# A change to a kernel

A Trainium2 kernel in raw Bass. Each change is traced through the code before it is run; then its result is given, and at the end why.

## The inputs

The reference program's inputs, by name, type and shape:

~~~text
x: float32 [8, 256, 128]
ctx_1024: float32 [8, 256, 128]
mask_BxSxS2_bf1: bool [8, 256, 256]
L0_attn_mem: float32 [64, 128]
L0_attn_wq: float32 [128, 128]
L0_attn_wk: float32 [128, 128]
L0_attn_wv: float32 [128, 128]
L0_attn_wo: float32 [128, 128]
L0_attn_w1: float32 [512, 128]
L0_attn_b1: float32 [512]
L0_attn_w2: float32 [128, 512]
L0_attn_b2: float32 [128]
L0_attn_lin1: float32 [128, 128]
L0_attn_lin2: float32 [128, 128]
L0_attn_alpha: float32 []
L0_attn_theta: float32 []
L0_xattn_wq: float32 [128, 128]
L0_xattn_bq: float32 [128]
L0_xattn_wk: float32 [128, 128]
L0_xattn_bk: float32 [128]
L0_xattn_wv: float32 [128, 128]
L0_xattn_bv: float32 [128]
L0_xattn_wo: float32 [128, 128]
L0_xattn_bo: float32 [128]
L0_ffn_router_w: float32 [8, 128]
L0_ffn_w1: float32 [8, 128, 512]
L0_ffn_w2: float32 [8, 512, 128]
L1_attn_W_Q: float32 [128, 128]
L1_attn_W_K: float32 [128, 128]
L1_attn_W_V: float32 [128, 128]
L1_xattn_igate_w: float32 [8, 384]
L1_xattn_igate_b: float32 [8]
L1_xattn_fgate_w: float32 [8, 384]
L1_xattn_fgate_b: float32 [8]
L1_xattn_out_w: float32 [128]
L1_ffn_gate_w: float32 [8, 128]
L1_ffn_gate_b: float32 [8]
L1_ffn_expert_w: float32 [8, 128, 128]
L1_ffn_expert_b: float32 [8, 128]
~~~

## The kernel

This version passes the check below. Parts that the changes do not touch are left out, as marked.

~~~python
from contextlib import ExitStack
import concourse.bass as bass
from concourse import mybir
F32 = mybir.dt.float32
BF16 = mybir.dt.bfloat16
U8 = mybir.dt.uint8
U32 = mybir.dt.uint32
ALU = mybir.AluOpType
ACT = mybir.ActivationFunctionType
AX = mybir.AxisListType
P = 128
B, S, D = 8, 256, 128
NB = 2
STEPS = B // NB
T = NB * S
# ... lines 16 to 23 left out
KB = P + WIN
# ... lines 25 to 33 left out
H2, DH2 = 8, 16
# ... lines 35 to 38 left out
TERMS = [(0, 0), (0, 1), (0, 2), (1, 0), (1, 1), (2, 0)]
class Signal:
    def __init__(self, sem, per=1, primed=0, extra=0):
        self.sem, self.per, self.primed, self.extra = sem, per, primed, extra
    def count(self, step):
        return self.per + (self.extra if is_first(step) else 0)
    def at(self, step, n=None):
        n = self.count(step) if n is None else n
        return self.sem, self.before(step)[1] + n
# ... lines 48 to 56 left out
class Chain:
    def __init__(self, eng, links, step):
        self.eng, self.links, self.step, self.n = eng, links, step, 0
    def link(self, ins, apart=None):
        self.n += 1
        ins.then_inc(self.links.sem, 1)
        if apart:
            wait_apart(self.eng, apart, *self.links.at(self.step, self.n))
        else:
            self.eng.wait_ge(*self.links.at(self.step, self.n))
    def mark(self, ins):
        self.n += 1
        ins.then_inc(self.links.sem, 1)
        return self.n
    def wait(self, n):
        self.eng.wait_ge(*self.links.at(self.step, n))
    def close(self):
        assert self.n == self.links.count(self.step), (self.links.sem, self.n)
def decoder_kernel(nc, a, out, parts_dram):
    with ExitStack() as ctx:
        def sb(name, shape, dt=F32, scope=ctx):
            return scope.enter_context(nc.sbuf_tensor(name, shape, dt))
        def signal(name, per=1, primed=0, extra=0):
            return Signal(ctx.enter_context(nc.semaphore(name)), per, primed, extra)
        bank = [ctx.enter_context(nc.psum_tensor(f"bank{i}", [P, 512], F32)) for i in range(8)]
# ... lines 82 to 145 left out
        NU = NB * QC
        MU_C = NB * H2
# ... lines 148 to 153 left out
        pTb_copied = signal("pTb_copied", NU, extra=1)
# ... lines 155 to 171 left out
        upd_pe = signal("upd_pe")
# ... lines 173 to 185 left out
        ctxT = sb("ctxT", [P, T], scope=stacks)
        def counted_on(old, per):
            return Signal(old.sem, per, primed=old.before(STEPS)[1])
        b_x_loaded = signal("b_x_loaded", 32)
        ctxT_loaded = signal("ctxT_loaded", 16)
        masks_loaded = signal("masks_loaded", 32)
# ... lines 192 to 196 left out
        lin1 = signal("lin1")
        lin_ready = signal("lin_ready")
        g_ready = signal("g_ready", 2)
        merged = signal("merged")
        merged_tr = signal("merged_tr")
# ... lines 202 to 210 left out
        kf_ready = signal("kf_ready")
# ... lines 212 to 214 left out
        k_saved = signal("k_saved", 16)
        q_saved = [signal(f"q_saved{j}", 16) for j in range(3)]
# ... lines 217 to 242 left out
        xt_m = counted_on(scores_a, NB)
# ... lines 244 to 249 left out
        slots_ready = counted_on(max_a, 1)
        x_twice = counted_on(exp_a, 1)
        scattered = signal("scattered", 16 * PAIRS)
        rows_loaded = [signal(f"rows_loaded{j}", 16) for j in range(2)]
        rows_tr = counted_on(norm_a, 2)
        rowsT_ready = counted_on(pT_a, 2)
        up_ready = signal("up_ready", 2 * FC)
        he_ready = signal("he_ready", 2 * FC)
        down_ready = signal("down_ready", 2)
        rows_out = counted_on(pTa_copied, 2)
# ... lines 260 to 267 stand in the diff
        rstd_1 = counted_on(mx_tr, 4)
        norm_1 = counted_on(neg_max_ready, 2 * NC)
        x_tr_1 = counted_on(sT_ready, 2)
        xt_1 = counted_on(exp_ready, 2)
        q_c = counted_on(pv_ready, 1)
        k_c = counted_on(o_copied, 1)
        v_c = counted_on(o_tr, 1)
# ... lines 275 to 279 left out
        var_5 = counted_on(o_tok_ready, 1)
        rstd_5 = counted_on(s_ready, 2)
        norm_5 = counted_on(r_scored, NC)
# ... lines 283 to 299 left out
        cs_ready = counted_on(ranks, MU_C)
        v2_ready = signal("v2_ready")
        MU = NB * H2
        DEEP = 3
        eu_ready = counted_on(k_copied, MU)
        decay_made = counted_on(v_copied, MU)
        decay_ready = signal("decay_ready", MU)
        c_ready = signal("c_ready", MU)
# ... lines 308 to 312 left out
        pooled_ready = counted_on(qk_ready, 1)
        rep_ready = counted_on(v_ready, 1)
        fl_ready = counted_on(q_copied, 1)
        fmax_ready = counted_on(oT_copied, 1)
        fe_ready = counted_on(vT_copied, 1)
        f_units = [(2 * cc + c, half) for cc in range(NC // 2) for half in range(2) for c in range(2)]
        FU = len(f_units)
        f_ready = signal("f_ready", FU)
        f_act = signal("f_act", FU)
        f_added = signal("f_added", FU // 2)
        out_saved = signal("out_saved", 16)
# ... lines 324 to 329 stand in the diff
        pool_c = counted_on(pred_a, 1)
        scope_a = ExitStack()
        xin = sb("xin", [P, NB, KW], scope=scope_a)
        xtok = sb("xtok", [P, NC + 1, P], scope=scope_a)
# ... lines 334 to 355 left out
        stage.close()
# ... lines 357 to 412 left out
        stage.close()
        stage = ExitStack()
        fb_row = sb("fb_row", [1, 1, E * P], scope=stage)
        fb_m = sb("fb_m", [1, E * P], BF16, scope=stage)
        stage.close()
# ... lines 418 to 424 stand in the diff
        Y = sb("Y", [P, NC, P], scope=scope_c)
        R = sb("R", [P, NC, P], scope=scope_c)
        mix_sum = sb("mix_sum", [P, NC, P], scope=scope_c)
        pair_rows = sb("pair_rows", [P, PAIRS, P], scope=scope_c)
        spot_i = sb("spot_i", [P, PAIRS], U32, scope=scope_c)
        pair_gate = sb("pair_gate", [P, PAIRS], scope=scope_c)
        bn = sb("bn", [P, NC, 6], scope=scope_c)
        mv = sb("mv", [P, NC, 2], scope=scope_c)
        log_var = sb("log_var", [P, NC], scope=scope_c)
        rstd = sb("rstd", [P, NC], scope=scope_c)
        bn_2 = sb("bn_2", [P, NC, 6], scope=scope_c)
        mv_2 = sb("mv_2", [P, NC, 2], scope=scope_c)
        log_var_2 = sb("log_var_2", [P, NC], scope=scope_c)
        rstd_2 = sb("rstd_2", [P, NC], scope=scope_c)
        c_ctxT = sb("c_ctxT", [P, T], scope=scope_c)
        ctx_tok = sb("ctx_tok", [P, NC, P], scope=scope_c)
        o5 = sb("o5", [P, NB, 2, S], scope=scope_c)
        o_tok = sb("o_tok", [P, NC, P], scope=scope_c)
        pooled_rep = sb("pooled_rep", [P, NB, P], scope=scope_c)
        fl = sb("fl", [P, NB, E], scope=scope_c)
        ftop = sb("ftop", [P, NB, 8], scope=scope_c)
        fe = sb("fe", [P, NB, E], scope=scope_c)
        fs = sb("fs", [P, 2, NB], scope=scope_c)
        fgate = sb("fgate", [P, NB, E], scope=scope_c)
# ... lines 449 to 453 left out
        stage.close()
# ... lines 455 to 461 left out
        gi, gf, gl, cs, ga, pm, gm = (hT[0:NB * H2, k, half * S:(half + 1) * S] for k in range(FC) for half in range(2) if (k, half) != (FC - 1, 1))
        pb2 = sb("pb2", [NB * H2, S], BF16, scope=stage)
        a_col = sb("a_col", [P, 2, NC, H2], scope=stage)
        em_col = sb("em_col", [P, 2, NC, H2], scope=stage)
        decay = sb("decay", [P, DEEP, S + P], scope=stage)
        cT = sb("cT", [P, 2, 4, S + P], scope=stage)
        den = sb("den", [P, NC, H2], scope=stage)
        hh = o_tok[:].rearrange("p c (h d) -> p c h d", d=DH2)
        hm = sb("hm", [P, 2, NC * H2], scope=stage)
        hrs = sb("hrs", [P, NC * H2], scope=stage)
        gl_act = cT[:].rearrange("p g j s -> p (g j s)")[:, 0:2048].rearrange("p (n f) -> p n f", n=4)
# ... lines 473 to 478 stand in the diff
        def chunks(i):
            return NC + (1 if is_first(i) else 0)
        def s_banks(u):
# ... lines 482 to 489 left out
        def c_bank(n):
            return bank[6 + n % 2]
# ... lines 492 to 531 left out
        def _(sp):
            for dst, src in first_w:
                sp.dma_start(dst, src).then_inc(first_loaded.sem, 16)
            def load_xin(i):
                sp.dma_start(xin[:, :, M:KW], a["xT"][:, bass.ds(i * T, T)].rearrange("d (b t) -> d b t", b=NB)).then_inc(xin_loaded.sem, 16)
            def load_xtok(i):
                sp.dma_start(xtok[:, 0:NC, :], a["x"].rearrange("b s d -> (b s) d")[bass.ds(i * T, T), :].rearrange("(c p) d -> p c d", p=P)).then_inc(xtok_loaded.sem, 16)
            load_xin(0)
            for dst, src in loads_w:
                sp.dma_start(dst, src).then_inc(load_w.sem, 16)
            load_xtok(0)
            sp.wait_ge(*sums_zero.at(0))
            for dst, src in late_w:
                sp.dma_start(dst, src).then_inc(late_loaded.sem, 16)
# ... lines 546 to 553 left out
            def load_x(i):
                rows_of = bass.ds(i * T, T)
                sp.dma_start(xT_in[:], a["xT"][:, rows_of]).then_inc(b_x_loaded.sem, 16)
                sp.dma_start(x_in[:], a["x"].rearrange("b s d -> (b s) d")[rows_of, :].rearrange("(c p) d -> p c d", p=P)).then_inc(b_x_loaded.sem, 16)
            def load_masks(i):
                rows_of = bass.ds(i * T, T)
                sp.dma_start(mask_q[:], a["mask_BxSxS2_bf1"].rearrange("b q k -> (b q) k")[rows_of, :].rearrange("(c p) k -> p c k", p=P)).then_inc(masks_loaded.sem, 16)
                sp.dma_start(mask_k[:], a["maskT"].rearrange("b k q -> (b k) q")[rows_of, :].rearrange("(c p) q -> p c q", p=P)).then_inc(masks_loaded.sem, 16)
            def load_ctxT(i):
                sp.dma_start(ctxT[:], a["ctxT"][:, bass.ds(i * T, T)]).then_inc(ctxT_loaded.sem, 16)
            def save_k(i):
                sp.wait_ge(*k_parts_ready.at(i))
                sp.dma_start(parts_dram[0].rearrange("j d t -> d j t"), k_parts[:]).then_inc(k_saved.sem, 16)
            def save_q(i):
                for j in range(3):
                    sp.wait_ge(*q_parts_ready.at(i, j + 1))
                    sp.dma_start(parts_dram[1, j], q_parts[:, j, :]).then_inc(q_saved[j].sem, 16)
            def stack_k(i):
                sp.wait_ge(*k_saved.at(i))
                for s in range(2):
                    for r, (_, part) in enumerate(TERMS):
                        lo = (2 * r + s) * DH1
                        sp.dma_start(k_stack[lo:lo + DH1, :, s, :], of_heads(0, part)[DH1 * s:DH1 * (s + 1)]).then_inc(k_stacked.sem, 16)
            def stack_q(i):
                for j in range(3):
                    sp.wait_ge(*q_saved[j].at(i))
                    for r in [r for r, term in enumerate(TERMS) if term[0] == j]:
# ... lines 581 to 605 left out
            sp.wait_ge(*x_twice.at(STEPS - 1))
            def load_rows(e):
                sp.dma_start(rows[0:ROWS, e % 2], expert_in[e * SLOTS:(e + 1) * SLOTS].rearrange("(t p) d -> p t d", p=ROWS)).then_inc(rows_loaded[e % 2].sem, 16)
            for e in range(2):
                load_rows(e)
            def load_ctx(i):
# ... lines 612 to 632 stand in the diff
                if i + 1 < STEPS:
                    sp.wait_ge(*pre_ready.at(i))
                    load_ctx(i + 1)
                    sp.wait_ge(*v2_ready.at(i))
                    load_ctx_tok(i + 1)
# ... lines 638 to 646 stand in the diff
        @block.gpsimd
        def _(pool):
            def select(made, tile, op, fill, base, pattern, channel):
                made.link(pool.affine_select(out=tile, in_=tile, compare_op=op, fill=fill, base=base,
                                             pattern=pattern, channel_multiplier=channel))
            made = Chain(pool, zeros_made, 0)
# ... lines 653 to 661 left out
            made.close()
# ... lines 663 to 675 left out
            made = Chain(pool, masks_made, 0)
# ... lines 677 to 686 left out
            made.close()
# ... lines 688 to 690 left out
            def split_k(i):
                pool.wait_ge(*kh_ready.at(i))
                pool_chain = Chain(pool, pool_b, i)
                pool_chain.link(pool.tensor_tensor(kr[:], kf[:], k_parts[:, 0, :], ALU.subtract), passed)
                pool_chain.link(pool.tensor_copy(k_parts[:, 1, :], kr[:]))
                pool.tensor_tensor(k_parts[:, 2, :], kr[:], k_parts[:, 1, :], ALU.subtract).then_inc(k_parts_ready.sem, 1)
                pool_chain.close()
            def masks(i):
                wait_apart(pool, passed, *masks_loaded.at(i))
                pool.tensor_scalar(add_q[:], mask_q[:], -1.0, -NEG, ALU.add, ALU.mult)
                pool.tensor_scalar(add_k[:], mask_k[:], -1.0, -NEG, ALU.add, ALU.mult).then_inc(masks_ready.sem, 1)
            def mix(i, following):
# ... lines 703 to 707 left out
                pool.tensor_tensor(vT_all[:, bass.ds(i * T, T)], Xm[:].rearrange("p c d -> p (c d)"), Xm[:].rearrange("p c d -> p (c d)"), ALU.add).then_inc(x_twice.sem, 1)
# ... lines 709 to 711 left out
                for n in range(PAIRS):
                    pool.indirect_dma_start(expert_in, bass.IndirectOffsetOnAxis(slot_i[:, n:n + 1], 0), Xm[:, n % NC, :], None).then_inc(scattered.sem, 16)
            split_k(0)
            masks(0)
            residual(0)
            pool.wait_ge(*slots_zero.at(0))
            with pool.Fori(0, STEPS - 1) as i:
# ... lines 719 to 725 stand in the diff
            def gather(i):
                wait_apart(pool, passed, *spots_ready.at(i))
                for b in range(NB):
                    for n in [j * NC + b * QC + c for j in range(2) for c in range(QC)]:
                        pool.indirect_dma_start(pair_rows[:, n, :], None, expert_out, bass.IndirectOffsetOnAxis(spot_i[:, n:n + 1], 0)).then_inc(gathered[b].sem, 16)
            def context_values(i):
# ... lines 732 to 734 left out
                pool.tensor_scalar(v2_aug[:, :, :, 0:DH2], ctx_tok[:].rearrange("p c (h d) -> p c h d", h=H2), float(DH2) ** -0.5, None, ALU.mult).then_inc(v2_ready.sem, 1)
# ... lines 736 to 755 left out
        def _(pe):
# ... lines 757 to 762 left out
            def swa_and_gradients(i):
# ... lines 764 to 788 left out
                def transposes(u):
# ... lines 790 to 792 left out
                    else:
                        pe.wait_ge(*pTa_copied.at(i, u))
                        pe.wait_ge(*pTb_copied.at(i, u))
# ... lines 796 to 804 left out
                def outputs(u):
                    b, c = units[u]
                    s = u % 2
                    pe.wait_ge(*pTb_copied.at(i, u + 1))
# ... lines 809 to 914 left out
            last.then_inc(upd_pe.sem, 1)
            def head(i, n):
                if n < FC:
                    if n == 0:
                        pe.wait_ge(*b_x_loaded.at(i))
                        pe.wait_ge(*kf_ready.at(i))
# ... lines 921 to 923 left out
                if n == 4:
                    pe.wait_ge(*hT_b.at(i))
                    pe.matmul(bank[1][:], w["L0_attn_lin1T"][:], vT_all[:, bass.ds(i * T, T)], start=True, stop=True).then_inc(lin1.sem, 1)
                if n == 5:
                    pe.wait_ge(*g_ready.at(i, 1))
# ... lines 929 to 934 left out
                if n == 7:
                    pe.wait_ge(*merged.at(i))
                    for c in range(NC):
                        last = pe.transpose(bank[1][:, c * P:(c + 1) * P], g1[:, c * P:(c + 1) * P], ident[:])
                    last.then_inc(merged_tr.sem, 1)
# ... lines 940 to 947 left out
            def keys(i):
                pe.wait_ge(*ctxT_loaded.at(i))
                pe.matmul(bank[1][:], w["L0_xattn_wkT"][:], ctxT[:], start=True, stop=True).then_inc(k_b.sem, 1)
# ... lines 951 to 1070 left out
            def experts():
# ... lines 1072 to 1091 left out
                def down(e):
                    pe.wait_ge(*he_ready.at(e))
                    for part in range(2):
                        if e > 0:
                            pe.wait_ge(*rows_out.at(e - 1, part + 1))
# ... lines 1097 to 1110 left out
            def first(i, n):
                par = i % 2
# ... lines 1113 to 1120 left out
                if n == 1:
# ... lines 1122 to 1124 left out
                    pe.matmul(bank[1][:], w["L1_attn_W_Q"][:], XT[:, par, :], start=True, stop=True).then_inc(q_c.sem, 1)
                    pe.matmul(bank[0][:], w["L1_attn_W_K"][:], XT[:, par, :], start=True, stop=True).then_inc(k_c.sem, 1)
# ... lines 1127 to 1159 left out
                if n == 6:
                    for c in range(NC):
                        pe.wait_ge(*norm_1.at(i, NC + c + 1))
                        last = pe.transpose(bank[0][:, c * P:(c + 1) * P], X[:, par, c, :], ident[:])
# ... lines 1164 to 1174 left out
            def gate_products(i, j):
                for b in range(NB):
                    src = XT[:, i % 2, b * S:(b + 1) * S] if j == 0 else c_ctxT[:, b * S:(b + 1) * S]
                    last = pe.matmul(bank[1][0:32 + NB * H2, 0:S], gates_w[:, b, j, :], src,
                                     start=(j == 1 and b == 0), stop=(j == 0 and b == NB - 1))
                return last
            def second(i, following):
                par = i % 2
                def decays(n):
                    if n >= 2:
                        pe.wait_ge(*decay_made.at(i, n - 1))
                    pe.matmul(e_bank(n)[:, 0:S], head_sel[:, n, :], neg_pm[:, par, :], start=True, stop=True).then_inc(eu_ready.sem, 1)
                def context_scores(n):
                    b, h = n // H2, n % H2
# ... lines 1189 to 1196 stand in the diff
                    pe.wait_ge(*c_ready.at(i, 4 * n + 4))
                    for c, lo, q0, width in ((0, 0, 0, S), (1, S, P, P)):
                        for j in range(4):
                            last = pe.matmul(bank[2 + b][32 * j:32 * j + 32, g * S + q0:g * S + q0 + width],
                                             v2_aug[:, b * QC + c, 4 * g + j, :], cT[:, g, j, lo:lo + width],
# ... lines 1202 to 1206 left out
                        for g in range(2):
                            last = pe.transpose(bank[2 + b][:, (c * 2 + g) * P:(c * 2 + g + 1) * P], o5[:, b, g, c * P:(c + 1) * P], ident[:])
                    last.then_inc(o5_tr.sem, 1)
# ... lines 1210 to 1218 stand in the diff
                    context_scores(n)
                    if n >= 5 and n % 4 == 1:
                        mixed(n // 4 - 1)
# ... lines 1222 to 1230 left out
                for b in range(NB):
                    for c in range(QC):
                        pe.wait_ge(*norm_4.at(i, b * QC + c + 1))
                        last = pe.transpose(bank[2 + b][:, c * P:(c + 1) * P], X[:, par, b * QC + c, :], ident[:])
                    last.then_inc(x_tr_4.sem, 1)
                for b in range(NB):
                    for c in range(QC):
                        last = pe.matmul(bank[7][:, b * P:(b + 1) * P], X[:, par, b * QC + c, :], ones[:], start=(c == 0), stop=(c == QC - 1))
                last.then_inc(pooled_ready.sem, 1)
                pe.wait_ge(*fb_ready.at(0))
                for n, (c, half) in enumerate(f_units):
# ... lines 1242 to 1269 left out
        def _(act):
            act.wait_ge(*mem_qk.at(0))
            act.copy(qT_mem[:], bank[1][:, 0:M]).then_inc(mem_q_done.sem, 1)
            def swa_and_gradients(i):
                nu = chunks(i)
                act.wait_ge(*qk_ready.at(i))
                act.copy(qT[:], bank[5][:]).then_inc(q_copied.sem, 1)
                for h in range(2, H0):
                    r = slice(DH0 * h, DH0 * h + DH0)
                    act.copy(kpad[r, h, :, M:KW], bank[6][r].rearrange("p (b t) -> p b t", b=NB)).then_inc(k_copied_too.sem, 1)
                act.wait_ge(*v_ready.at(i))
                for b in range(NB):
                    for j, n in enumerate([P, P, M]):
                        act.copy(vtok[0:n, b, j, :], v_banks[b][0:n, j * P:(j + 1) * P]).then_inc(v_copied.sem, 1)
# ... lines 1284 to 1301 left out
                for u, (b, c) in enumerate(units[:nu]):
# ... lines 1303 to 1309 left out
                    else:
                        act.copy(probsT_a[:, s], bank[3][:]).then_inc(pTa_copied.sem, 1)
# ... lines 1312 to 1320 left out
                act.copy(oT[:, 0:T], bank[7][:]).then_inc(oT_copied.sem, 1)
                if is_first(i):
                    act.copy(oT[:, T:T + M], bank[1][:, 0:M]).then_inc(oT_copied.sem, 1)
# ... lines 1324 to 1333 left out
                if is_first(i):
                    act.wait_ge(*swa_ready.at(i))
                    act.copy(vT_mem[:], bank[2][:, 0:M]).then_inc(vT_copied.sem, 1)
                act.wait_ge(*eT_tr.at(i))
                act.copy(etok[:, 0:NC, :], bank[7][:].rearrange("p (c d) -> p c d", c=NC)).then_inc(etok_copied.sem, 1)
                if is_first(i):
                    act.copy(etok[0:M, NC, :], bank[1][0:M, 0:P]).then_inc(etok_copied.sem, 1)
# ... lines 1341 to 1351 left out
            def head(i, n):
# ... lines 1353 to 1355 left out
                if n == 4:
                    act.wait_ge(*k_parts_ready.at(i))
                    act.wait_ge(*lin1.at(i))
                    act.activation(g1[:], bank[1][:], ACT.Tanh, scale=0.5).then_inc(g_ready.sem, 1)
                if n == 6:
                    act.wait_ge(*lin_ready.at(i))
                    act.activation(g2[:], bank[1][:], ACT.Tanh, scale=0.5).then_inc(g_ready.sem, 1)
# ... lines 1363 to 1368 left out
                if n == 8:
                    act.wait_ge(*x_tr_h.at(i))
                    act.copy(XT1[:], bank[1][:]).then_inc(xt_h.sem, 1)
            def keys(i):
                act.wait_ge(*k_b.at(i))
                act.activation(kf[:], bank[1][:], ACT.Identity, bias=x_bk[:, 0:1]).then_inc(kf_ready.sem, 1)
                act.wait_ge(*kf_ready.at(i))
                act.copy(k_parts[:, 0, :], kf[:]).then_inc(kh_ready.sem, 1)
# ... lines 1377 to 1384 left out
            def mix(i, following):
                def copy_outputs(b, half):
# ... lines 1387 to 1389 left out
                    act.copy(o_heads[:, 2 * half:2 * half + 2, :], bank[0][:].rearrange("p (g q) -> p g q", g=2)).then_inc(o_copied.sem, 1)
# ... lines 1391 to 1408 left out
                act.copy(o_T[:], bank[0][:]).then_inc(o_T_ready.sem, 1)
                roots(mv_m, log_var_m, recip_m, var_m, rstd_m, lambda s, n: s.at(i, n))
                for b in range(NB):
                    act.wait_ge(*x_tr_m.at(i, b + 1))
                    act.copy(XTm[:, b * S:(b + 1) * S], bank[7 - b][:, 0:S]).then_inc(xt_m.sem, 1)
# ... lines 1414 to 1428 left out
            def first(i, n):
                par = i % 2
                if n == 0:
                    root(mv, log_var, rstd, var_1, rstd_1, i, 0)
                if n == 1:
                    act.wait_ge(*x_tr_1.at(i, 1))
                    act.copy(XT[:, par, :], bank[0][:]).then_inc(xt_1.sem, 1)
                if n == 2:
                    act.wait_ge(*q_c.at(i))
                    act.copy(aq[:], bank[1][:]).then_inc(aq_ready.sem, 1)
                if n == 3:
                    act.wait_ge(*v_c.at(i))
                    act.copy(av[:], bank[1][:].rearrange("p (c d) -> p c d", c=NC)).then_inc(aq_ready.sem, 1)
# ... lines 1442 to 1450 left out
                if n == 5:
                    for b in range(NB):
                        act.wait_ge(*apT_ready.at(i, b + 1))
                        act.copy(apT[:, b, :], bank[b][:, 0:3 * P]).then_inc(apT_copied.sem, 1)
                if n == 6:
                    root(mv, log_var, rstd, var_1, rstd_1, i, 1)
# ... lines 1457 to 1463 stand in the diff
                    act.activation(gl[:], cs[:], ACT.Ln, bias=1.0).then_inc(ln_ready.sem, 1)
                if n == 9:
                    act.wait_ge(*cols_ready.at(i))
                    act.copy(a_col[:, par].rearrange("p (b c) h -> p c b h", b=NB), cols[:, 0]).then_inc(a_col_ready.sem, 1)
            cols = bank[0][:, 0:2 * NC * H2].rearrange("p (n c b h) -> p n c b h", n=2, c=QC, b=NB)
            def second(i, following):
                par = i % 2
                def copy_mixed(b):
                    act.wait_ge(*pv2_ready.at(i, 2 * b + 2))
                    act.copy(o5[:, b], bank[2 + b][:].rearrange("p (g q) -> p g q", g=2)).then_inc(o5_copied.sem, 1)
                if i > 0:
                    act.preload_act_table_set(LOG_EXP)
                act.activation(em_col[:, par].rearrange("p (b c) h -> p c b h", b=NB), cols[:, 1], ACT.Exp, scale=-1.0).then_inc(em_col_ready.sem, 1)
                act.wait_ge(*a_col_ready.at(i))
                for n in range(MU):
                    b, h = n // H2, n % H2
                    act.wait_ge(*eu_ready.at(i, n + 1))
                    if n >= DEEP:
                        act.wait_ge(*c_ready.at(i, n - DEEP + 1))
                    act.activation(decay[:, n % DEEP, 0:S], e_bank(n)[:, 0:S], ACT.Exp, bias=a_col[:, par, b * QC, h:h + 1])
                    act.activation(decay[:, n % DEEP, S:S + P], e_bank(n)[:, P:S], ACT.Exp, bias=a_col[:, par, b * QC + 1, h:h + 1]).then_inc(decay_made.sem, 1)
# ... lines 1485 to 1494 left out
                act.activation(hm[:, 1, :], hm[:, 0, :], ACT.Ln, bias=eps[:, 0:1], scale=1.0 / DH2).then_inc(rstd2_ready.sem, 1)
# ... lines 1496 to 1500 left out
                for b in range(NB):
                    act.wait_ge(*x_tr_4.at(i, b + 1))
                    act.copy(XT[:, par, b * S:(b + 1) * S], bank[2 + b][:, 0:S]).then_inc(xt_4.sem, 1)
# ... lines 1504 to 1531 left out
        def _(dve):
# ... lines 1533 to 1543 left out
            def swa_and_gradients(i):
# ... lines 1545 to 1550 left out
                def maxima(u):
# ... lines 1552 to 1557 left out
                    for h in range(H0):
                        src = s_banks(u)[h // 2][0:n, (h % 2) * KB:(h % 2) * KB + keys]
# ... lines 1560 to 1572 left out
                for u, (b, c) in enumerate(units[:nu]):
                    s = u % 2
                    dve.wait_ge(*pT_a.at(i, u + 1))
                    if c is None:
                        dve.memset(probsT_b[:, s, 0:1], 0.0).then_inc(pTb_copied.sem, 1)
                    else:
                        dve.tensor_copy(probsT_b[:, s], bank[4][0:WIN]).then_inc(pTb_copied.sem, 1)
# ... lines 1580 to 1584 left out
                dve.tensor_copy(vT_all[:, bass.ds(i * T, T)], bank[0][:]).then_inc(vT_copied.sem, 1)
# ... lines 1586 to 1621 left out
            for n, (new, old, grad, step_of) in enumerate(pairs):
                if n == 2:
                    dve.wait_ge(*upd_pe.at(0))
# ... lines 1625 to 1633 left out
            dve.tensor_tensor(fb_parts[64:65, :], fb_row[:, 0], fb_m[:], ALU.subtract).then_inc(fb_ready.sem, 1)
            def statistics(chain, x, st, m, ready, parts=NB, done=None):
                part = [range(p * NC // parts, (p + 1) * NC // parts) for p in range(parts)]
# ... lines 1637 to 1648 left out
            def head(i, n, chain):
                if n == 4:
                    dve.wait_ge(*g_ready.at(i, 1))
# ... lines 1652 to 1655 left out
                if n == 6:
                    dve.wait_ge(*g_ready.at(i))
                    chain.link(dve.scalar_tensor_tensor(g2[:], g2[:], 1.0, memT[:], ALU.add, ALU.mult))
                    dve.tensor_tensor(g1[:], g1[:], g2[:], ALU.add).then_inc(merged.sem, 1)
                if n == 7:
                    dve.wait_ge(*merged_tr.at(i))
# ... lines 1662 to 1664 left out
                if n == 8:
                    dve.wait_ge(*rstd_h.at(i))
                    for c in range(NC):
                        dve.tensor_scalar(X1[:, c, :], R1[:, c, :], mv_h[:, c, 0:1], recip_h[:, c:c + 1], ALU.subtract, ALU.mult).then_inc(x_norm_h.sem, 1)
                if n == 9:
# ... lines 1670 to 1676 left out
                    dve.tensor_tensor(q_parts[:, 2, :], qr[:], q_parts[:, 1, :], ALU.subtract).then_inc(q_parts_ready.sem, 1)
# ... lines 1678 to 1683 left out
            def mix(i, following):
# ... lines 1685 to 1687 left out
                def negated(m):
# ... lines 1689 to 1696 left out
                    dve.tensor_tensor(dst[64:72], neg_r[:], neg_m[:], ALU.subtract).then_inc(neg_max_ready.sem, 1)
# ... lines 1698 to 1733 left out
                dve.wait_ge(*x_twice.before(i))
                for b in range(NB):
                    dve.wait_ge(*rstd_m.at(i, 2 * (b + 1)))
                    for c in range(b * QC, (b + 1) * QC):
                        dve.tensor_scalar(Xm[:, c, :], Rm[:, c, :], mv_m[:, c, 0:1], recip_m[:, c:c + 1], ALU.subtract, ALU.mult).then_inc(x_norm_m.sem, 1)
# ... lines 1739 to 1745 left out
                dve.tensor_tensor(share[:, 0, :], top[:, :, 1], top[:, :, 0], ALU.subtract).then_inc(share_diff.sem, 1)
# ... lines 1747 to 1765 left out
                dve.tensor_copy(spots_all[:, bass.ds(i * PAIRS, PAIRS)], spot)
                chain.link(dve.tensor_tensor(slot_f[:], spot, trash[:], ALU.subtract))
# ... lines 1768 to 1774 left out
                dve.tensor_tensor(gates_all[:, bass.ds(i * PAIRS, PAIRS)], share[:, 2:4, :].rearrange("p j c -> p (j c)"), kept, ALU.mult)
                chain.close()
            def experts():
# ... lines 1778 to 1783 left out
                def rows_of(e):
                    for part in range(2):
                        dve.wait_ge(*down_ready.at(e, part + 1))
                        if e >= 2:
# ... lines 1788 to 1797 stand in the diff
            def first(i, n, chain):
                par = i % 2
                if n == 0:
                    chain.link(dve.tensor_copy(pair_gate[:], gates_all[:, i * PAIRS:(i + 1) * PAIRS]))
# ... lines 1802 to 1818 left out
                if n == 1:
                    dve.wait_ge(*rstd_1.at(i, 2))
                    for c in range(NC):
                        dve.tensor_scalar(X[:, par, c, :], mix_sum[:, c, :], mv[:, c, 0:1], rstd[:, c:c + 1], ALU.subtract, ALU.mult).then_inc(norm_1.sem, 1)
# ... lines 1823 to 1833 left out
                if n == 4:
# ... lines 1835 to 1838 left out
                    for c in range(NC):
                        last = dve.scalar_tensor_tensor(mix_sum[:, c, :], bank[0][:, c * P:(c + 1) * P], ast[:, 3, c:c + 1], X[:, par, c, :], ALU.mult, ALU.add)
                        if c % QC == QC - 1:
                            done.append(dve_c1.at(i, chain.mark(last)))
                    statistics(chain, mix_sum, bn, mv, var_1, done=done)
                if n == 5:
                    dve.wait_ge(*rstd_1.at(i))
# ... lines 1846 to 1855 stand in the diff
                    chain.link(dve.tensor_tensor_scan(cs[:], ones16[:], gf[:], 0.0, ALU.mult, ALU.add))
                    chain.link(dve.tensor_tensor(ga[:], gi[:], cs[:], ALU.subtract))
                    chain.link(dve.tensor_tensor_scan(pm[:], ones16[:], ga[:], NEG, ALU.mult, ALU.max))
                    dve.tensor_tensor(gm[:], cs[:], pm[:], ALU.add).then_inc(pm_ready.sem, 1)
                if n == 8:
                    parts = neg_pm[:, par, :]
                    chain.link(dve.tensor_scalar(parts[0:GR], pm[:], -1.0, None, ALU.mult))
                    chain.link(dve.scalar_tensor_tensor(gi[:], pm[:], -1.0, parts[0:GR], ALU.mult, ALU.subtract))
                    chain.link(dve.tensor_copy(pb2[:], gi[:]))
                    dve.tensor_copy(parts[32:32 + GR], pb2[:])
                    dve.tensor_tensor(parts[64:64 + GR], gi[:], pb2[:], ALU.subtract).then_inc(neg_pm_ready.sem, 1)
                    chain.close()
            def output(i):
# ... lines 1869 to 1871 left out
                for c in range(NC):
                    dve.tensor_scalar(Y[:, c, :], R[:, c, :], mv_2[:, c, 0:1], rstd_2[:, c:c + 1], ALU.subtract, ALU.mult).then_inc(norm_5.sem, 1)
            def second(i, following):
                par = i % 2
                chain = Chain(dve, dve_c2, i)
                chain_1 = Chain(dve, dve_c1, i + 1) if following else None
                h3 = hh.rearrange("p c h d -> p (c h) d")
                hs3 = R[:].rearrange("p c (h d) -> p (c h) d", d=DH2)
                def normaliser(b, part):
                    src = bank[2 + b][:].rearrange("p (c h j) -> p c h j", c=QC, h=H2)
                    cc = slice(b * QC, (b + 1) * QC)
                    ch = slice(b * QC * H2, (b + 1) * QC * H2)
                    wide = [P, QC * H2, DH2]
                    if part == 0:
# ... lines 1886 to 1904 left out
                for n in range(MU):
                    g, j = (n // 4) % 2, n % 4
                    dve.wait_ge(*decay_ready.at(i, n + 1))
                    dve.wait_ge(*cs_ready.at(i, n + 1))
                    if n >= 8 and n % 4 == 0:
                        dve.wait_ge(*pv2_ready.at(i, n // 4 - 1))
                    dve.tensor_tensor(cT[:, g, j, :], c_bank(n)[:, 0:S + P], decay[:, n % DEEP, :], ALU.mult).then_inc(c_ready.sem, 1)
# ... lines 1912 to 1934 left out
                for b in range(NB):
                    dve.wait_ge(*rstd_4.at(i, 2 * (b + 1)))
                    for c in range(b * QC, (b + 1) * QC):
                        dve.tensor_scalar(X[:, par, c, :], R[:, c, :], mv_2[:, c, 0:1], rstd_2[:, c:c + 1], ALU.subtract, ALU.mult).then_inc(norm_4.sem, 1)
# ... lines 1939 to 2004 left out
    for new, old in _TRANSPOSED.items():
# ... lines 2006 to 2022 left out
~~~

## The check

Each version is built for the chip and then run in the instruction-level simulator with its race detector on. The run must end, and the outputs must be finite and agree with the reference within bounds. A version can fail by a data race, a semaphore race, a deadlock, NaN or inf, wrong values, a read of memory that it has not written, or a refusal by the build. The simulator fills memory that was never written with NaN and refuses most reads of bytes that still belong to an earlier tile.

## Change 1, to the kernel above

~~~diff
--- before.py
+++ after.py
@@ -260,8 +260,15 @@
         rows_saved = [signal(f"rows_saved{j}", 16) for j in range(2)]
         c_ctxT_loaded = signal("c_ctxT_loaded", 16)
         ctx_tok_loaded = signal("ctx_tok_loaded", 16)
-        kpad2_zero = counted_on(pTb_copied, 1)
-        kpad2_loaded = signal("kpad2_loaded", 16 * H2)
+        cf_loaded = counted_on(k_saved, 16)
+        cp_saved = counted_on(q_saved[0], 16)
+        xp_saved = counted_on(q_saved[1], 16 * 3)
+        kc_stacked = [counted_on(old, 16 * len(TERMS)) for old in (masks_loaded, b_x_loaded)]
+        qc_stacked = counted_on(ctxT_loaded, 16 * len(TERMS))
+        cp_ready = counted_on(kf_ready, 1)
+        xp_copied = counted_on(g_ready, 2)
+        xp_rest = counted_on(merged, 1)
+        xp_done = counted_on(merged_tr, 1)
         spots_ready = counted_on(pv_a, 1)
         gathered = [signal(f"gathered{b}", 16 * PAIRS // NB) for b in range(NB)]
         var_1 = counted_on(s_read, 2 * NB)
@@ -324,6 +331,7 @@
         fb_ready = counted_on(eT_tr, 1)
         dve_b = signal("dve_b", 32)
         dve_c1 = counted_on(dve_a, 28)
+        dve_cp = counted_on(upd_pe, 3)
         dve_c2 = counted_on(dve_b, 62)
         dve_h = signal("dve_h", 4)
         pool_b = signal("pool_b", 2)
@@ -418,7 +426,13 @@
         scope_b.close()
         stacks.close()
         scope_c = ExitStack()
-        kpad2 = sb("kpad2", [P, H2, T], scope=scope_c)
+        kc_stack = sb("kc_stack", [DH2 * len(TERMS), 2, H2, T], BF16, scope=scope_c)
+        qc_stack = sb("qc_stack", [DH2 * len(TERMS), H2, T], BF16, scope=scope_c)
+        cf = sb("cf", [P, T], scope=scope_c)
+        cr = sb("cr", [P, T], scope=scope_c)
+        cp = sb("cp", [P, 3, T], BF16, scope=scope_c)
+        xp = sb("xp", [P, 3, T], BF16, scope=scope_c)
+        xr = sb("xr", [P, T], scope=scope_c)
         v2_aug = sb("v2_aug", [P, NC, H2, 32], scope=scope_c)
         X = sb("X", [P, 2, NC, P], scope=scope_c)
         XT = sb("XT", [P, 2, T], scope=scope_c)
@@ -473,6 +487,8 @@
         stage.close()
         scope_c.close()
         expert_in = nc.dram_tensor("expert_in", (E * SLOTS + PAIRS * P, D), F32, kind="Internal").ap()
+        c_parts = nc.dram_tensor("c_parts", (3, P, B * S), BF16, kind="Internal").ap()
+        x_parts = nc.dram_tensor("x_parts", (2, 3, P, T), BF16, kind="Internal").ap()
         expert_out = nc.dram_tensor("expert_out", (E * SLOTS, D), F32, kind="Internal").ap()
         block = ctx.enter_context(nc.Block())
         units = [(b, c) for b in range(NB) for c in range(QC)] + [(0, None)]
@@ -612,21 +628,47 @@
                 sp.dma_start(c_ctxT[:], a["ctxT"][:, bass.ds(i * T, T)]).then_inc(c_ctxT_loaded.sem, 16)
             def load_ctx_tok(i):
                 sp.dma_start(ctx_tok[:], a["ctx_1024"].rearrange("b s d -> (b s) d")[bass.ds(i * T, T), :].rearrange("(c p) d -> p c d", p=P)).then_inc(ctx_tok_loaded.sem, 16)
-            def load_kpad2(i):
-                for h in range(H2):
-                    r = slice(DH2 * h, DH2 * h + DH2)
-                    sp.dma_start(kpad2[r, h, :], a["ctxT"][r, bass.ds(i * T, T)]).then_inc(kpad2_loaded.sem, 16)
+            def load_cf(i):
+                sp.dma_start(cf[:], a["ctxT"][:, i * T:(i + 1) * T]).then_inc(cf_loaded.sem, 16)
+            def save_cp(i):
+                sp.wait_ge(*cp_ready.at(i))
+                sp.dma_start(c_parts[:, :, i * T:(i + 1) * T].rearrange("j d t -> d j t"), cp[:]).then_inc(cp_saved.sem, 16)
+            def stack_kc(i):
+                for r, (_, part) in enumerate(TERMS):
+                    src = c_parts[part, :, i * T:(i + 1) * T].rearrange("(h d) t -> d h t", d=DH2)
+                    sp.dma_start(kc_stack[DH2 * r:DH2 * (r + 1), i % 2], src).then_inc(kc_stacked[i % 2].sem, 16)
+            def stack_qc(i):
+                sp.wait_ge(*xp_copied.at(i, 1))
+                sp.dma_start(x_parts[i % 2, 0], xp[:, 0, :]).then_inc(xp_saved.sem, 16)
+                sp.wait_ge(*xp_copied.at(i, 2))
+                sp.dma_start(x_parts[i % 2, 1], xp[:, 1, :]).then_inc(xp_saved.sem, 16)
+                sp.wait_ge(*xp_done.at(i))
+                sp.dma_start(x_parts[i % 2, 2], xp[:, 2, :]).then_inc(xp_saved.sem, 16)
+                sp.wait_ge(*xp_saved.at(i))
+                if i > 0:
+                    sp.wait_ge(*cs_ready.at(i - 1))
+                for r, (part, _) in enumerate(TERMS):
+                    src = x_parts[i % 2, part].rearrange("(h d) t -> d h t", d=DH2)
+                    sp.dma_start(qc_stack[DH2 * r:DH2 * (r + 1)], src).then_inc(qc_stacked.sem, 16)
+            load_cf(0)
             for e in range(E):
                 if e + 2 < E:
                     sp.wait_ge(*rows_tr.at(e))
                     load_rows(e + 2)
+                if e < STEPS:
+                    save_cp(e)
+                    if e + 1 < STEPS:
+                        load_cf(e + 1)
                 if e == 2:
                     load_ctx(0)
                     load_ctx_tok(0)
-                    sp.wait_ge(*kpad2_zero.at(0))
-                    load_kpad2(0)
+                if e == STEPS:
+                    sp.wait_ge(*cp_saved.at(STEPS - 1))
+                    for i in range(2):
+                        stack_kc(i)
                 sp.wait_ge(*rows_out.at(e))
                 sp.dma_start(expert_out[e * SLOTS:(e + 1) * SLOTS].rearrange("(t p) d -> p t d", p=ROWS), rows_y[0:ROWS, e % 2]).then_inc(rows_saved[e % 2].sem, 16)
+            stack_qc(0)
             def save(i):
                 sp.dma_start(out.rearrange("b s d -> (b s) d")[bass.ds(i * T, T), :].rearrange("(c p) d -> p c d", p=P), Y[:]).then_inc(out_saved.sem, 16)
             for i in range(STEPS):
@@ -638,9 +680,11 @@
                 if i > 0:
                     sp.wait_ge(*norm_5.at(i - 1))
                     save(i - 1)
+                if i + 2 < STEPS:
+                    sp.wait_ge(*cs_ready.at(i))
+                    stack_kc(i + 2)
                 if i + 1 < STEPS:
-                    sp.wait_ge(*c_ready.at(i))
-                    load_kpad2(i + 1)
+                    stack_qc(i + 1)
             sp.wait_ge(*norm_5.at(STEPS - 1))
             save(STEPS - 1)
             sp.wait_ge(*out_saved.before(STEPS))
@@ -719,7 +763,7 @@
                 mix(i, True)
             mix(STEPS - 1, False)
             pool.wait_ge(*scattered.at(STEPS - 1))
-            pool.memset(kpad2[:], 0.0).then_inc(kpad2_zero.sem, 1)
+            pool.wait_ge(*x_twice.at(STEPS - 1))
             pool.memset(v2_aug[:], 0.0).then_inc(pool_c.sem, 1)
             pool.wait_ge(*pool_c.at(0))
             pool.memset(v2_aug[:, :, :, DH2:DH2 + 1], float(DH2) ** -0.5)
@@ -1189,8 +1233,8 @@
                     if n >= 2:
                         pe.wait_ge(*c_ready.at(i, n - 1))
                     for lo, q0, width, c in ((0, b * S, S, 0), (S, b * S + P, P, 1)):
-                        last = pe.matmul(c_bank(n)[:, lo:lo + width], kpad2[:, h, b * S + c * P:b * S + (c + 1) * P],
-                                         XT[:, par, q0:q0 + width], start=True, stop=True)
+                        last = pe.matmul(c_bank(n)[:, lo:lo + width], kc_stack[:, par, h, b * S + c * P:b * S + (c + 1) * P],
+                                         qc_stack[:, h, q0:q0 + width], start=True, stop=True)
                     last.then_inc(cs_ready.sem, 1)
                 def mixed(n):
                     b, g = n // 2, n % 2
@@ -1210,9 +1254,10 @@
                 if i > 0:
                     pe.wait_ge(*f_act.at(i - 1))
                 pe.wait_ge(*neg_pm_ready.at(i))
-                pe.wait_ge(*kpad2_loaded.at(i))
                 pe.wait_ge(*v2_ready.at(i))
                 decays(0)
+                pe.wait_ge(*kc_stacked[par].at(i // 2))
+                pe.wait_ge(*qc_stacked.at(i))
                 for n in range(MU):
                     if n + 1 < MU:
                         decays(n + 1)
@@ -1457,7 +1502,12 @@
                 if n == 7:
                     act.wait_ge(*x_tr_1.at(i))
                     act.copy(XT[:, par, :], bank[0][:]).then_inc(xt_1.sem, 1)
+                    if i > 0:
+                        act.wait_ge(*xp_saved.at(i - 1))
+                    act.copy(xp[:, 0, :], bank[0][:]).then_inc(xp_copied.sem, 1)
                 if n == 8:
+                    act.wait_ge(*xp_rest.at(i))
+                    act.copy(xp[:, 1, :], xr[:]).then_inc(xp_copied.sem, 1)
                     act.wait_ge(*abs_ready.at(i))
                     act.activation(cs[:], gl[:], ACT.Exp, scale=-1.0).then_inc(ef_ready.sem, 1)
                     act.wait_ge(*ef_ready.at(i))
@@ -1788,10 +1838,22 @@
                             dve.wait_ge(*rows_saved[e % 2].at(e // 2 - 1))
                         t = slice(part * (TILES // 2), (part + 1) * (TILES // 2))
                         dve.tensor_copy(rows_y[0:ROWS, e % 2, t, :], bank[2 + part][0:ROWS, 0:TILES // 2 * P].rearrange("p (t d) -> p t d", d=P)).then_inc(rows_out.sem, 1)
+                def split_context(i):
+                    chain = Chain(dve, dve_cp, i)
+                    dve.wait_ge(*cf_loaded.at(i))
+                    if i > 0:
+                        dve.wait_ge(*cp_saved.at(i - 1))
+                    chain.link(dve.tensor_copy(cp[:, 0, :], cf[:]))
+                    chain.link(dve.tensor_tensor(cr[:], cf[:], cp[:, 0, :], ALU.subtract))
+                    chain.link(dve.tensor_copy(cp[:, 1, :], cr[:]))
+                    dve.tensor_tensor(cp[:, 2, :], cr[:], cp[:, 1, :], ALU.subtract).then_inc(cp_ready.sem, 1)
+                    chain.close()
                 columns(0)
                 for e in range(E):
                     if e + 1 < E:
                         columns(e + 1)
+                    if e < STEPS:
+                        split_context(e)
                     rows_of(e)
             def spots(i):
                 dve.tensor_copy(spot_i[:], spots_all[:, bass.ds(i * PAIRS, PAIRS)]).then_inc(spots_ready.sem, 1)
@@ -1846,10 +1908,14 @@
                     for c in range(NC):
                         dve.tensor_scalar(X[:, par, c, :], mix_sum[:, c, :], mv[:, c, 0:1], rstd[:, c:c + 1], ALU.subtract, ALU.mult).then_inc(norm_1.sem, 1)
                 if n == 6:
+                    dve.wait_ge(*xp_copied.at(i, 1))
+                    dve.tensor_tensor(xr[:], XT[:, par, :], xp[:, 0, :], ALU.subtract).then_inc(xp_rest.sem, 1)
                     dve.wait_ge(*pre_ready.at(i))
                     dve.tensor_scalar(gi[:], bank[1][0:GR, 0:S], gates_b[0:GR, 0:1], None, ALU.add)
                     chain.link(dve.tensor_scalar(gf[:], bank[1][32:32 + GR, 0:S], gates_b[32:32 + GR, 0:1], None, ALU.add))
                     dve.scalar_tensor_tensor(gl[:], gf[:], -1.0, gf[:], ALU.mult, ALU.max).then_inc(abs_ready.sem, 1)
+                    dve.wait_ge(*xp_copied.at(i))
+                    dve.tensor_tensor(xp[:, 2, :], xr[:], xp[:, 1, :], ALU.subtract).then_inc(xp_done.sem, 1)
                 if n == 7:
                     dve.wait_ge(*ln_ready.at(i))
                     chain.link(dve.scalar_tensor_tensor(gf[:], gf[:], 0.0, gl[:], ALU.min, ALU.subtract))
~~~

### Trace

1. The diff, hunk by hunk.
- Signals: `kpad2_zero` and `kpad2_loaded` go. `cf_loaded`, `cp_saved`, `xp_saved`, `kc_stacked` (two), `qc_stacked`, `cp_ready`, `xp_copied`, `xp_rest` and `xp_done` arrive, all made by `counted_on` over older semaphores.
- `dve_cp = counted_on(upd_pe, 3)`: a chain semaphore for the Vector engine.
- Buffers: `kpad2` goes. `kc_stack`, `qc_stack`, `cf`, `cr`, `cp`, `xp` and `xr` arrive in `scope_c`.
- DRAM: `c_parts` and `x_parts`.
- SP: `load_cf`, `save_cp`, `stack_kc` and `stack_qc`, called in the expert loop and in the step loop.
- Pool: the `kpad2` memset goes, and a wait on `x_twice` comes before the `v2_aug` memset.
- PE: scores read `kc_stack` and `qc_stack`; waits on `kc_stacked` and `qc_stacked` replace the one on `kpad2_loaded`.
- ACT: `first` writes `xp[:, 0]` at n == 7 and `xp[:, 1]` at n == 8.
- DVE: `split_context(e)` in the expert loop; in `first`, n == 6 gains `xr` and `xp[:, 2]`.

2. Sizes and operand legality. `kc_stack` is 2·8·512·2 = 16384 bytes per partition on 16·6 = 96 partitions, and `qc_stack` is 8192. `cf`, `cr` and `xr` are 2048 each, `cp` and `xp` 3072 each: 36864 bytes against the 16384 of `kpad2`. The total of all scopes cannot be formed from the printed lines. The score matmul has 96 contraction rows from partition 0, both operands BF16, at most 256 output columns in one bank. The copy into `xp[:, 0, :]` reads PSUM on ScalarE, which is allowed. The stacking DMAs keep their partitions in dim 0 on the SBUF side. No illegal operand appears.

3. Do six stacked terms cover the product? `stack_kc` uses the second index of each pair in `TERMS`, `stack_qc` the first. Row block r holds `(part of x, part of ctx)` for the same r, with blocks of 16 rows. Contraction over 96 rows therefore gives the sum of six products for head h, which closes the question of values.

4. What base does `counted_on` give? It is `Signal(old.sem, per, primed=old.before(STEPS)[1])`, with STEPS = 8 // 2 = 4. The body of `before` is left out. Its uses fix its meaning: `at(step, n)` is `before(step)[1] + n`, so `before(step)` is the count after all earlier steps, and the printed `sp.wait_ge(*out_saved.before(STEPS))` waits for all four saves. The new base is thus the old signal's total only if the old signal is raised in each of four steps.

5. That condition for each new signal.
- `k_saved`: one DMA of 16 in `save_k(i)`, base 64. `cf_loaded.at(0)` = 80, raised by `load_cf(0)`.
- `q_saved[0]` and `q_saved[1]`: one DMA each per `save_q(i)`, base 64. `cp_saved.at(0)` = 80; `xp_saved.at(0)` = 64 + 48 = 112, from three DMAs.
- `masks_loaded` and `b_x_loaded`: 32 per step, base 128. Each `stack_kc` adds 96: `kc_stacked[0].at(0)` = 224 for i = 0, `.at(1)` = 320 for i = 2; `kc_stacked[1]` serves i = 1 and 3. The index `i // 2` agrees.
- `ctxT_loaded`: 16 per step, base 64; `qc_stacked.at(0)` = 160.
- `kf_ready`: raised once in `keys(i)`, base 4; `cp_ready.at(0)` = 5.
- `g_ready`: two per step, base 8. `merged` and `merged_tr`: one per step in `head`, base 4 each.
All of these close, given that each is a per-step signal as printed.

6. The same test for `upd_pe`. It is `signal("upd_pe")`, per = 1, so `upd_pe.before(4)[1]` = 4 and `dve_cp` starts counting at 4. Who raises it? The line is `last.then_inc(upd_pe.sem, 1)`, at the body level of `_(pe)`, between the inner functions and `def head`. It is in no step function and in no step loop. Its printed reader is `if n == 2: dve.wait_ge(*upd_pe.at(0))`, inside `for n, (new, old, grad, step_of) in enumerate(pairs)`, with the literal step 0. It is a once-only signal: the semaphore rests at 1, not at 4.

7. `split_context(0)` run with those numbers. It waits `cf_loaded.at(0)`, then
`chain.link(dve.tensor_copy(cp[:, 0, :], cf[:]))`.
`link` sets n = 1, raises `upd_pe.sem` to 2, and executes `self.eng.wait_ge(*self.links.at(self.step, self.n))`. That is `before(0)[1] + 1` = 4 + 1 = 5. The semaphore holds 2. The next raise on it is the second link, which stands behind this wait in DVE's own program.

8. Could something else lift it by 3? No other printed line names `upd_pe` or raises `dve_cp.sem`. Lines 809 to 914 are left out, but the one increment that closes them is outside any step loop, and the wait at step 0 expects a total of 1. Later users of `dve_cp` all sit in `split_context` after the blocked wait. Nothing printed supplies the missing 3.

9. Does the build object earlier? `Chain.close` asserts `self.n == self.links.count(self.step)`: three links against per = 3, so it holds. `counted_on` does no check that the old signal was raised four times.

10. What follows the block. DVE is held before `rows_of(0)`, so `rows_out` is not raised. SP in trip e = 0 sits at `save_cp(0)`, waiting on `cp_ready.at(0)` = 5, which only DVE's fourth instruction raises. PE's later `down(e)` waits on `rows_out` as well. No engine can release another.

11. Remaining places, briefly. `xr` is written after `xp_copied.at(i, 1)`, and ACT's second copy waits on `xp_rest`; `xp[:, 2]` waits on the full `xp_copied`, whose n == 8 copy comes after `xr`. `xp` is rewritten after `xp_saved.at(i - 1)`. `qc_stack` is overwritten after `cs_ready.at(i - 1)`, which counts all 16 score units. `kc_stack[:, i % 2]` for i + 2 follows `cs_ready.at(i)`. These close.

12. Could a race be met before the hang? `load_cf(0)` writes `cf`, whose bytes belonged to closed scopes, after `x_twice.at(STEPS - 1)`. Which old tile lies under it is in left-out lines, so this stays open, as possible only. The `v2_aug` memset has gained a wait on `x_twice` of the last step.

13. Weighing. The certain fault, on every schedule, is the base of `dve_cp`: a wait for 5 on a semaphore that has reached 2, in the first link of the first `split_context`. The open question under `cf` is weaker, since nothing printed shows an overlap without order. The forecast is that the run stops with DVE, SP and PE waiting.

Verdict before the run: it deadlocks (chance of passing: 4 in 100).

### Result

The version deadlocked.

~~~text
DeadlockException: Deadlock detected!
simulate(): machine quiescent with 10 timeline(s) still parked — deadlock:
  Core 0: DVE waits for an instruction of its own.
  The program has branches, so an instruction said to be still to come may never run.
  Core 0: DVE is stuck at I-6266 (TensorTensor, kernel.py:1847): upd_pe (Sem143) is 2 and must be >= 5. DVE I-6266 (TensorTensor, kernel.py:1847) would add 1, but DVE is stuck at it; 10 more instructions would add to it.
  Core 0: SP is stuck at I-253 (DMACopy, kernel.py:635): kf_ready (Sem168) is 4 and must be >= 5. DVE I-6270 (TensorTensor, kernel.py:1849) would add 1, but comes 2 instructions after I-6266, where DVE is stuck; 3 more instructions would add to it.
  Core 0: PE is stuck at I-2643 (EventSemaphore, just before kernel.py:1134): pT_a (Sem123) is 21 and must be >= 22. DVE I-6277 (TensorCopy, kernel.py:1833) would add 1, but comes 6 instructions after I-6266, where DVE is stuck; 11 more instructions would add to it.
  Core 0: ACT is stuck at I-4497 (EventSemaphore, just before kernel.py:1468): up_ready (Sem207) is 16 and must be >= 17. PE I-2644 (Matmult, kernel.py:1134) would add 1, but comes 1 instruction after I-2643, where PE is stuck; 4
~~~

## Trying a fix

Steps 6 and 7 found it: DVE's line has upd_pe at 2, waiting for 5, in the first link on dve_cp. counted_on assumes four raises; upd_pe has one. A fresh semaphore starts dve_cp at zero, taking the place of the removed kpad2_loaded.

~~~diff
--- before.py
+++ after.py
@@ -332,5 +332,5 @@
         dve_b = signal("dve_b", 32)
         dve_c1 = counted_on(dve_a, 28)
-        dve_cp = counted_on(upd_pe, 3)
+        dve_cp = signal("dve_cp", 3)
         dve_c2 = counted_on(dve_b, 62)
         dve_h = signal("dve_h", 4)
~~~

The three links of split_context(0) now wait for 1, 2 and 3, which DVE itself raises, so cp_ready and the rows can follow. The semaphore total equals that before the change. The other new bases match four raised steps. Left open are old tiles under cf and the later reader of bank[0] in the xp copy; both are likely ordered, but the hang hid every later line. A pass is more likely than not. Chance of passing: 77 in 100.

The patched version passed the check.

The run confirms that a semaphore starting at zero lets every link be reached, and that no fault lay hidden behind the hang in the simulator; the patched version was not run on a chip. The patch cures the fault: all three links keep their waits, and no order is added. It gives up one semaphore, the number that dropping `kpad2_loaded` had freed. By the printed code, a base of 1 on `upd_pe`, through `primed=1`, should be another mend (not run; the body of `before` is left out). The doubts over `cf` and `bank[0]` rested on left-out lines.

## Why change 1 failed

A wait for at least a count can be met only if the raises that do not stand behind it add up to at least that count. `counted_on` takes its base from `old.before(STEPS)[1]`, which presumes an old signal raised its full count in each of the four steps. Before the change nothing printed was counted on `upd_pe`, so its single raise met its single wait.

On a chip the same wait would never be met, by the code's arithmetic, and the run would hang (not run).

The trace in hindsight. The forecast was right, and steps 6 and 7 decided it. Recounted, the bases in step 5 agree with the printed signals, and the message's line for SP confirms that of `kf_ready`. Step 8 rested partly on left-out lines; the message settles it, since the semaphore stood where the printed raises leave it. Step 4 inferred `before` from its uses, and the count that DVE waits for confirms it. The doubt over `cf` in step 12 is settled for the simulator by the patched version, which changes just the line of `dve_cp`. The space total left open in step 2 fits, since the version was built.

To carry over. When a new signal is counted on an old semaphore from a base of `before(STEPS)`, check that the raises on the old semaphore add up to that base; where they fall short and the remaining raises stand behind the first wait, that wait is never met.
